# A change to a kernel

A Trainium2 kernel in raw Bass for eight cores. Each change is traced through the code before it is run; then its result is given, and at the end why.

## The inputs

From the reference program:

~~~python
kernel_name = 'mk_macaron_d2_jaxref_r4_1ac6cd'
~~~

The reference program's inputs, by name, type and shape, before any split over the cores:

~~~text
L0_attn_x: float32 [2, 2048, 256]
L0_attn_norm1_w: float32 [256]
L0_attn_norm2_w: float32 [256]
L0_attn_in_proj_w: float32 [1280, 256]
L0_attn_out_proj_w: float32 [256, 256]
L0_attn_fc_w: float32 [1024, 256]
L0_attn_proj_w: float32 [256, 1024]
L0_ffn_gamma: float32 [256]
L0_ffn_beta: float32 [256]
L0_ffn_w_q: float32 [2048, 256]
L0_ffn_keys: float32 [8, 64, 2, 128]
L0_ffn_key_in: float32 [4096, 256]
L0_ffn_key_out: float32 [4096, 256]
L1_attn_wq: float32 [16, 256, 16]
L1_attn_bq: float32 [16, 1, 16]
L1_attn_wk: float32 [16, 256, 16]
L1_attn_bk: float32 [16, 1, 16]
L1_attn_wv: float32 [16, 256, 16]
L1_attn_bv: float32 [16, 1, 16]
L1_attn_wo: float32 [256, 256]
L1_attn_bo: float32 [256]
L1_ffn_gate_W: float32 [256, 8]
L1_ffn_gate_b: float32 [8]
L1_ffn_expert_W: float32 [8, 256, 256]
L1_ffn_expert_b: float32 [8, 256]
~~~

## The kernel

This version passes the check below. Parts that the changes do not touch are left out, as marked.

~~~python
from contextlib import ExitStack
import numpy as np
import concourse.bass as bass
from concourse import mybir
F32 = mybir.dt.float32
F16 = mybir.dt.float16
BF16 = mybir.dt.bfloat16
U32 = mybir.dt.uint32
U16 = mybir.dt.uint16
ALU = mybir.AluOpType
ACT = mybir.ActivationFunctionType
AX_X = mybir.AxisListType.X
P = 128
D = 256
DH = D // P
LN_EPS = 1e-5
def wait_count(eng, sem, count):
    if count > 0:
        eng.wait_ge(sem, count)
# ... lines 20 to 23 left out
class Chip:
# ... lines 25 to 34 left out
    def sb(self, name, shape, dt=F32):
        return self.stack.enter_context(self.nc.sbuf_tensor(f"{self.name}_{name}", shape, dt))
    def ps(self, name, shape, dt=F32):
        return self.stack.enter_context(self.nc.psum_tensor(f"{self.name}_{name}", shape, dt))
    def sem(self, name):
        self.sems.append(self.nc.alloc_semaphore(name=f"{self.name}_{name}"))
        return self.sems[-1]
# ... lines 42 to 53 left out
def row_statistics(c, st, NT, mean, rstd, var_eps=None, x=None, x_in=None):
    Q = NT // 4
    w = [c.sb(f"rows_w{i}", [P, NT]) for i in range(4)]
# ... lines 57 to 61 left out
    def statistics(dve):
        for t in range(NT if x_in is not None else 0):
# ... lines 64 to 67 left out
        m0, v0, m1, v1 = (st[:, 0:NT, k] for k in (1, 2, 4, 5))
        dve.tensor_tensor(w[0][:], m0, m1, ALU.add)
        dve.tensor_tensor(w[1][:], m0, m1, ALU.subtract)
# ... lines 71 to 97 left out
def peer_ffn(nc, name, x, st, ident, ident16, NALL, NT, w, yT_dram, keys_dram, x_in=None):
    gamma, beta, w_q, keysT, key_inT, key_out = w
    H, K, NK, KD = 8, 8, 64, 128
    NE = NK * NK
    NJ = NE // P
    JG = 4
    NG = NJ // JG
    HK = H * K
    S = 2 * H * NK
    HM = P // 4
    MQ = P // 2 // NG
    WS = 4096.0
    KS = 64.0
    PS = 16.0
    RING = 4
    LAG = 3
    LEAD = 4
    with Chip(nc, name) as c:
        SPLIT_KEYS = x_in is not None
        keyin = c.sb("keyin", [P, 2, DH * NE], F16)
        keyout = c.sb("keyout", [P, 2, NJ * D], F16)
        wcp = c.sb("wcp", [P, 2, DH, S], F16)
        shift = c.sb("shift", [P, S], F16)
        shift_rows = c.sb("shift_rows", [P, P], F16)
        RT = LEAD + 1
        yTp = c.sb("yTp", [P, RT, 2, DH, P], F16)
        y_in = [c.sem(f"y_in{k}") for k in range(RT)]
        def load_y(sp, u):
            sp.dma_start(yTp[:, u % RT].rearrange("p q h n -> p (q h n)"), yT_dram[u, :, :]).then_inc(y_in[u % RT], 16)
# ... lines 127 to 132 left out
        KEYS = tuple((buf, which, part) for which, buf in enumerate((keyin, keyout)) for part in range(2))
        with Chip(nc, name + "a") as a:
# ... lines 135 to 141 left out
            yTh = a.sb("yTh", [P, RY, 2, DH, 2, P], F16)
            wc = a.sb("wc", [P, DH, S])
            shift_wide, shift_high = a.sb("shift_wide", [P, S]), a.sb("shift_high", [P, S], F16)
# ... lines 145 to 152 left out
            psT = a.ps("psT", [P, RY, 512])
            psW = a.ps("psW", [P, 2, 512])
# ... lines 155 to 165 left out
            KEPT = NT // 2
# ... lines 167 to 184 left out
            with nc.Block() as block:
# ... lines 186 to 205 left out
                def key_rest(dve, i):
                    dve.wait_ge(key_high, i + 1)
                    dve.scalar_tensor_tensor(out=piece_of(keyin, 1, i), in0=raw[:, i % RAW, :], scalar=KS,
                                             in1=piece_of(keyin, 0, i), op0=ALU.mult, op1=ALU.subtract
                                             ).then_inc(keys_low, 1)
                @block.gpsimd
                def _(pool):
# ... lines 213 to 215 left out
                    for i in range(PAIRS):
                        if i < KEPT:
                            pool.wait_ge(yT_ready, i + 1)
                            pool.tensor_tensor(yTh[:, i % RY, 1], yT[:, i % RY], yTh[:, i % RY, 0], ALU.subtract
                                               ).then_inc(y_low, 1)
                @block.vector
                def _(dve):
                    statistics(dve)
                    def y_pair(i, k):
                        wait_count(dve, transposed, i - RY + 1)
                        for a in range(2):
                            t = 2 * i + a
                            ins = dve.tensor_scalar(y[:, i % RY, a, :], tile_of(x, t), mean[:, one(t)], rstd[:, one(t)],
                                                    ALU.subtract, ALU.mult)
# ... lines 230 to 259 left out
                    dve.tensor_tensor(xbias[:], gb[:, 1, :], rt[:], ALU.subtract)
                    dve.tensor_scalar(xscale[:], xscale[:], KS, None, ALU.mult)
# ... lines 262 to 264 left out
                    for h in range(DH):
                        dve.wait_ge(scaled_high, h + 1)
                        dve.scalar_tensor_tensor(out=wcp[:, 1, h, :], in0=wc[:, h, :], scalar=xscale[:, h:h + 1],
                                                 in1=wcp[:, 0, h, :], op0=ALU.mult, op1=ALU.subtract)
                    dve.wait_ge(shift_copied, 2)
                    dve.tensor_tensor(shift[:], shift_wide[:], shift_high[:], ALU.subtract)
# ... lines 271 to 306 left out
                def _(act):
                    root(act)
                    def yT_pair(i, k):
# ... lines 310 to 313 left out
                        if i < KEPT:
                            act.activation(yTh[:, i % RY, 0].rearrange("p h a n -> p (h a n)"), psT[:, i % RY, :], ACT.Copy)
                        act.activation(yT[:, i % RY].rearrange("p h a n -> p (h a n)"), psT[:, i % RY, :], ACT.Copy
                                       ).then_inc(yT_ready, 1)
                        if SPLIT_KEYS:
                            act.wait_ge(keys_in[i % RAW], 16 * (i // RAW + 1))
                            act.activation(piece_of(keyin, 0, i), raw[:, i % RAW, :], ACT.Copy, scale=KS
# ... lines 321 to 323 left out
                    for n, pairs in enumerate(FOLDS):
                        pairs_of(act, FOLDS[n - 1] if n else 2, pairs, yT_pair)
                        act.wait_ge(folded, n + 1)
                        act.activation(wc[:, n // 2, (n % 2) * 512:(n % 2 + 1) * 512], psW[:, n % 2, :],
                                       ACT.Copy).then_inc(fold_copied, 1)
# ... lines 329 to 332 left out
                    for h in range(DH):
                        act.activation(wcp[:, 0, h, :], wc[:, h, :], ACT.Identity, scale=xscale[:, h:h + 1]
                                       ).then_inc(scaled_high, 1)
                    for n in range(2):
                        act.wait_ge(shift_done, n + 1)
                        act.activation(shift_high[:, n * 512:(n + 1) * 512], psW[:, n, :], ACT.Copy, scale=KS)
                        act.activation(shift_wide[:, n * 512:(n + 1) * 512], psW[:, n, :], ACT.Copy, scale=KS
                                       ).then_inc(shift_copied, 1)
        with Chip(nc, name + "b") as b:
# ... lines 342 to 344 left out
            topf = b.sb("topf", [P, K, 2 * H], F16)
            pairs = b.sb("pairs", [P, H * K * K])
            pair = pairs[:].rearrange("p (h a b) -> p h a b", h=H, a=K)
            hot = pairs[:].bitcast(F16).rearrange("p (k n) -> p k n", k=K)
# ... lines 349 to 351 left out
            ixy = b.sb("ixy", [P, 2, HK], F16)
            upper = b.sb("upper", [P, 2, HK], F16)
# ... lines 354 to 359 left out
            cat = b.sb("cat", [P, NC, 2, HK], F16)
            catT = b.sb("catT", [P, 2, NC, P // 2], F16)
            iota8 = b.sb("iota8", [P, K, 2 * HK], U16)
            MI = 4
            MB = HM // MI
            iota64 = b.sb("iota64", [P, NK, MI], F16)
            left = b.sb("left", [P, 2, MB, P, MI], F16)
            right = b.sb("right", [P, 2, 2, MB, 2 * NJ, MI], F16)
# ... lines 368 to 377 stand in the diff
            expo_ready, ex_ready, cat_ready, cat_turned, catT_ready = (
                b.sem(n) for n in ("expo_ready", "ex_ready", "cat_ready", "cat_turned", "catT_ready"))
# ... lines 380 to 386 stand in the diff
            SPLITS = {(-LEAD, NG - 1): 4, (1 - LEAD, 0): 2, (1 - LEAD, 1): 2, (1 - LEAD, 2): 2,
                      (2 - LEAD, 0): 3, (2 - LEAD, 1): 3}
            assert sum(SPLITS.values()) == PIECES and JG * P == PIECE
            def splits(t, g):
                first = sum(n for at, n in SPLITS.items() if at < (t, g))
                return range(first, first + SPLITS.get((t, g), 0) if SPLIT_KEYS else first)
            def run(eng, step):
                for t in range(-LEAD, NT):
# ... lines 395 to 400 stand in the diff
                    pool.iota(iota8[:], [[1, K], [0, 2 * HK]], base=0, channel_multiplier=0)
                    pool.iota(iota64[:], [[1, NK], [0, MI]], base=0, channel_multiplier=0,
                              allow_small_or_imprecise_dtypes=True).then_inc(consts, 1)
                    def step(t, i, k=None):
                        for g in range(NG):
                            for i in splits(t, g):
                                pool.wait_ge(out_high, i + 1)
                                pool.tensor_tensor(piece_of(keyout, 1, i), G[:, i % RING, :], piece_of(keyout, 0, i),
                                                   ALU.subtract).then_inc(out_low, 1)
                    run(pool, step)
                @block.sync
                def _(sp):
                    def load_out_keys(i):
                        wait_count(sp, out_low, i - RING + 1)
                        src = key_out.rearrange("(c j) d -> c (j d)", j=NJ)
                        sp.dma_start(G[:, i % RING, :], src[:, i * PIECE:(i + 1) * PIECE]).then_inc(out_in[i % RING], 16)
                    def step(t, i, k=None):
                        k = t % 2 if k is None else k
                        u = t + LEAD
                        if has(u) and u >= LEAD:
                            wait_count(sp, o_done, NG * (u - RT + 1))
# ... lines 422 to 434 left out
                def _(pe):
                    PASSES = ((0, 0), (0, 1), (1, 0))
                    def experts(t, g, k, i):
                        if g == 0:
# ... lines 439 to 463 stand in the diff
                    def build(u, q):
                        h = q // (NG // 2)
                        pe.wait_ge(factors_ready, 2 * u + h + 1)
                        wait_count(pe, A_ready, NG * u + q - 1)
                        for n in range(MQ):
                            mb, mi = divmod((q * MQ + n) % HM, MI)
# ... lines 470 to 473 left out
                    def similarities(u, s):
                        pe.wait_ge(y_in[u % RT], 16 * (u // RT + 1))
                        wait_count(pe, sim_copied, 2 * u + s)
                        cols = slice(s * 512, (s + 1) * 512)
                        for h in range(DH):
                            for n, (wp, yp) in enumerate(PASSES):
                                pe.matmul(psS[:], yTp[:, u % RT, yp, h, :], wcp[:, wp, h, cols],
                                          start=(h == 0 and n == 0), stop=False)
                        pe.matmul(psS[:], shift_rows[:], shift[:, cols], start=False, stop=True).then_inc(sims_done, 1)
                    def turn(u):
                        pe.wait_ge(cat_ready, u + 1)
                        wait_count(pe, catT_ready, u)
                        for n in range(NC):
                            mm = pe.transpose(psI[:, n * P:(n + 1) * P], cat[:, n, :, :].rearrange("p s n -> p (s n)"),
                                              ident16[:])
                        mm.then_inc(cat_turned, 1)
                    def step(t, i, k=None):
                        k = t % 2 if k is None else k
                        for g in range(NG):
                            if has(t):
                                experts(t, g, k, i)
                            if g == 1 and has(t + 2):
                                turn(t + 2)
# ... lines 497 to 510 stand in the diff
                        for i in splits(t, g):
                            act.wait_ge(out_in[i % RING], 16 * (i // RING + 1))
                            act.activation(piece_of(keyout, 0, i), G[:, i % RING, :], ACT.Copy, scale=KS)
                            act.activation(G[:, i % RING, :], G[:, i % RING, :], ACT.Copy, scale=KS).then_inc(out_high, 1)
# ... lines 515 to 537 stand in the diff
                                wait_count(act, factors_ready, 2 * v - 2)
                                for s in range(2):
                                    src = psI[64 * s:64 * s + 64, 0:NC * P].rearrange("p (n s m) -> p n s m", n=NC, s=2)
                                    ins = act.activation(catT[64 * s:64 * s + 64, k, :, :], src[:, :, s, :], ACT.Copy)
                                ins.then_inc(catT_ready, 1)
                            if has(t + 1):
                                act.wait_ge(built, NG * (t + 1) + g + 1)
                                wait_count(act, prod_ready, NG * t)
                                dst = A[:, 1 - k, :, :].rearrange("p j (s m) -> p j s m", s=2)[:, :, :, g * MQ:(g + 1) * MQ]
                                src = psA[:, g % 2, :].rearrange("p (m s j) -> p j s m", s=2, j=NJ)
                                act.activation(dst, src, ACT.Copy, scale=PS / WS).then_inc(A_ready, 1)
                            if g == 6 and has(t + 3):
                                act.wait_ge(expo_ready, t + 4)
                                act.activation(ex[:], expo[:], ACT.Exp, scale=1 / KS).then_inc(ex_ready, 1)
                            if g in (4, 6) and has(u):
                                half = g // 6
                                act.wait_ge(sims_done, 2 * u + half + 1)
                                wait_count(act, sim_used, u)
# ... lines 556 to 561 stand in the diff
                    def product(t, g, k):
# ... lines 563 to 575 stand in the diff
                        def row(n):
                            return catT[:, k, n, ms].rearrange("p (b i) -> p b i", i=MI).unsqueeze(2).broadcast_to([P, MB, NK, MI])
                        if stage == 0:
                            dve.wait_ge(catT_ready, u + 1)
                            wait_count(dve, built, NG * (u - 1) + (NG // 2) * (h + 1))
# ... lines 581 to 590 left out
                    def picks(u, g):
# ... lines 592 to 608 left out
                        elif g == 3:
                            dve.drain()
                            dve.tensor_tensor(expo[:], best[:], best[:, 0:1, :].broadcast_to([P, K, H]),
                                              ALU.subtract).then_inc(expo_ready, 1)
# ... lines 613 to 625 left out
                        elif g == 6:
# ... lines 627 to 633 left out
                            dve.tensor_scalar(upper[:, 1, :], ixy[:, 1, :], float(NJ), 1.0, ALU.is_ge, ALU.subtract)
                        else:
# ... lines 636 to 648 left out
                                op0=ALU.mult, op1=ALU.mult)
                            weighted(wt[:].rearrange("p (k h) -> p k h", h=H))
                            for n in range(2):
                                weighted(cat[:, 3, n, :].rearrange("p (k h) -> p k h", h=H))
                            dve.tensor_scalar(cat[:, 1, :, :], cat[:, 0, :, :], -float(NK), None, ALU.add)
# ... lines 654 to 671 stand in the diff
                                factors(t + 2, 0, 3, k)
                            if has(t):
                                product(t, g, k)
                            if g < 3 and has(t + 1):
                                factors(t + 1, 1, g, 1 - k)
                            if 4 <= g < 7 and has(t + 2):
                                factors(t + 2, 0, g - 4, k)
                            if g == LAG + 2 and (has(t - 1) or has(t + 3)):
                                dve.drain()
                                if has(t - 1):
# ... lines 682 to 695 stand in the diff
    gate_w, gate_b, expert_w, expert_b = w
    E, KTOP = 8, 2
    SCORE_EPS, W_MIN = 1e-4, 0.1
    KS = 512.0
    PASSES = ((0, 0), (0, 1), (1, 0))
    GT = 4
    NGR = NT // GT
    DUOS = 2 * E // 2
    with Chip(nc, name) as c:
        mean, rstd = c.sb("mean", [P, NT]), c.sb("rstd", [P, NT])
        ew = c.sb("ew", [P, DH, E * D])
        ewp = c.sb("ewp", [P, 2, DH, E * D], F16)
# ... lines 708 to 714 left out
        yTp = c.sb("yTp", [P, 2, 2, GT, DH, P], F16)
# ... lines 716 to 727 left out
        psY = c.ps("psY", [P, 2, 2, 512])
        psT = c.ps("psT", [P, 512])
        psL = c.ps("psL", [P, 512])
        psG = c.ps("psG", [P, 512])
        psB = c.ps("psB", [P, 512])
        w_in, consts = c.sem("w_in"), c.sem("consts")
        y_ready, turned, turn_copied = c.sem("y_ready"), c.sem("turned"), c.sem("turn_copied")
        w_high, w_split, parts_ready = c.sem("w_high"), c.sem("w_split"), c.sem("parts_ready")
# ... lines 736 to 745 left out
        def has(n):
            return 0 <= n < NGR
# ... lines 748 to 760 left out
        _, statistics, root = row_statistics(c, st, NT, mean, rstd)
        with nc.Block() as block:
            @block.gpsimd
            def _(pool):
                pool.iota(iota[:], [[1, E]], base=0, channel_multiplier=0).then_inc(consts, 1)
                def step(n, k):
                    for half in range(2 if has(n + 1) else 0):
                        pool.wait_ge(turn_copied, turns_before(n + 1) + half + 1)
                        tiles = slice(2 * half, 2 * half + 2)
                        pool.tensor_tensor(yTp[:, 1 - k, 1, tiles, :, :], yT[:, 1 - k, tiles, :, :],
                                           yTp[:, 1 - k, 0, tiles, :, :], ALU.subtract).then_inc(parts_ready, 1)
# ... lines 772 to 784 left out
            def _(pe):
# ... lines 786 to 822 left out
                def duo(n, u, k):
# ... lines 824 to 826 left out
                    if ep == 0:
                        pe.wait_ge(parts_ready, 2 * n + tp + 1)
                    wait_count(pe, duo_used, DUOS * n + u - 1)
                    for a in range(2):
                        for h in range(DH):
                            for q, (yp, wp) in enumerate(PASSES):
                                mm = pe.matmul(psY[:, u % 2, a, :], yTp[:, k, yp, 2 * tp + a, h, :],
# ... lines 834 to 852 left out
            def _(act):
                root(act)
                def copy_tiles(n, half, k):
                    act.wait_ge(turned, turns_before(n) + half + 1)
                    tiles = slice(2 * half, 2 * half + 2)
                    act.activation(yT[:, k, tiles, :, :].rearrange("p a h n -> p (a h n)"), psT[:], ACT.Copy)
                    act.activation(yTp[:, k, 0, tiles, :, :].rearrange("p a h n -> p (a h n)"), psT[:], ACT.Copy
                                   ).then_inc(turn_copied, 1)
                def copy_comb(n):
                    act.wait_ge(turned, turns_of_comb(n) + 1)
                    wait_count(act, bias_done, 2 * n)
                    act.activation(combT[:].rearrange("e a n -> e (a n)"), psT[0:E, :], ACT.Copy
                                   ).then_inc(turn_copied, 1)
                def step(n, k):
# ... lines 867 to 869 left out
                    if n == -1:
                        act.wait_ge(w_in, 16 * (3 + DH))
                        for h in range(DH):
                            act.activation(ewp[:, 0, h, :], ew[:, h, :], ACT.Copy, scale=KS).then_inc(w_high, 1)
# ... lines 874 to 883 left out
            def _(dve):
                statistics(dve)
                def normalise(n):
                    wait_count(dve, turned, turns_before(n - 1) + 2 if n > 0 else 0)
                    for a in range(GT):
                        t = GT * n + a
                        ins = dve.tensor_scalar(y[:, a, :], tile_of(x, t), mean[:, one(t)], rstd[:, one(t)],
                                                ALU.subtract, ALU.mult)
                    ins.then_inc(y_ready, 1)
                def route_scores(n):
# ... lines 894 to 898 left out
                    dve.tensor_tensor(diff[:], score[:], big[:].unsqueeze(2).broadcast_to([P, GT, E]), ALU.subtract
                                      ).then_inc(diff_ready, 1)
                def route_weights(n, k, piece):
# ... lines 902 to 917 left out
                    else:
# ... lines 919 to 923 left out
                        dve.tensor_scalar(prob[:], prob[:], W_MIN, 0.5 / KTOP / KS, ALU.max, ALU.mult)
# ... lines 925 to 931 left out
                def combine(n, u, k):
                    ep, tp = u % (E // 2), u // (E // 2)
                    for q in range(2):
                        e = 2 * ep + q
                        dve.drain()
                        if q == 0:
                            dve.wait_ge(duo_done, DUOS * n + u + 1)
                        for a in range(2):
                            ta = 2 * tp + a
                            xt = tile_of(x, GT * n + ta)
                            ins = dve.scalar_tensor_tensor(out=xt, in0=psY[:, u % 2, a, q * D:(q + 1) * D],
                                                           scalar=comb[:, k, ta, e:e + 1], in1=xt,
                                                           op0=ALU.mult, op1=ALU.add)
                    ins.then_inc(duo_used, 1)
                def add_bias(n, half):
# ... lines 947 to 949 left out
                    xt = x[:, t:t + 2, :].rearrange("p a n -> p (a n)")
                    dve.tensor_tensor(xt, psB[:], xt, ALU.add).then_inc(bias_added, 1)
                dve.wait_ge(consts, 1)
                def step(n, k):
                    if n == -1:
                        normalise(0)
                        for h in range(DH):
                            dve.wait_ge(w_high, h + 1)
                            dve.scalar_tensor_tensor(out=ewp[:, 1, h, :], in0=ew[:, h, :], scalar=KS, in1=ewp[:, 0, h, :],
                                                     op0=ALU.mult, op1=ALU.subtract).then_inc(w_split, 1)
                        dve.tensor_scalar(eb[:], eb[:], KS, None, ALU.mult).then_inc(w_split, 1)
                    for u in range(DUOS):
                        if has(n):
                            combine(n, u, k)
# ... lines 964 to 986 left out
def recurrent_block(nc, name, x, st, ident, NT, SEQ, w):
# ... lines 988 to 992 left out
    NS = NT // GT
# ... lines 994 to 997 left out
    KS = 512.0
# ... lines 999 to 1001 left out
    with Chip(nc, name) as c:
        mean, rstd, var_eps = c.sb("mean", [P, NT]), c.sb("rstd", [P, NT]), c.sb("var_eps", [P, NT])
# ... lines 1004 to 1011 left out
        wip = c.sb("wip", [P, 2, DH, PARTS * D], F16)
        wfp = c.sb("wfp", [P, 2, DH, F], F16)
        wpp = c.sb("wpp", [P, 2, MF, D], F16)
        n1, n2 = c.sb("n1", [P, DH]), c.sb("n2", [P, DH])
        scale1 = c.sb("scale1", [P, NT])
        t1, t2, t3 = c.sb("t1", [P, NT]), c.sb("t2", [P, NT]), c.sb("t3", [P, NT])
# ... lines 1018 to 1023 left out
        h1p = c.sb("h1p", [P, 2, DH, SEG], F16)
# ... lines 1025 to 1037 left out
        h2p = c.sb("h2p", [P, 2, DH, SEG], F16)
        hidp = c.sb("hidp", [P, 2, MF, SEG], F16)
        PR = 3
        psR = c.ps("psR", [P, PR, 512])
        psT = c.ps("psT", [P, 512])
        psX = c.ps("psX", [P, 2, 512])
        psM = c.ps("psM", [P, 2, 512])
# ... lines 1045 to 1059 left out
        def before(n, uses):
            return sum(uses(e) for e in range(-2, n))
        def proj_base(n):
            return before(n, lambda e: TILES_P * runs(e + 1) + MF * runs(e - 1) + DH * runs(e))
# ... lines 1064 to 1067 left out
        def turns_h1(n):
            return before(n, lambda e: 2 * runs(e - 1) + 2 * runs(e + 2))
# ... lines 1070 to 1079 left out
        _, statistics, root = row_statistics(c, st, NT, mean, rstd, var_eps)
        with nc.Block() as block:
            @block.gpsimd
            def _(pool):
# ... lines 1084 to 1100 left out
                def low_turned(src, parts, base, done):
                    for half in range(2):
                        cols = slice(2 * half * P, 2 * (half + 1) * P)
                        pool.wait_ge(turn_copied, base + half + 1)
                        pool.tensor_tensor(parts[:, 1, :, cols], src[:, :, cols], parts[:, 0, :, cols], ALU.subtract
                                           ).then_inc(done, 1)
                def step(n, k):
                    if runs(n + 2):
                        low_turned(h1T, h1p, turns_h1(n), h1_parts)
                    if runs(n - 1):
                        low_turned(h2T, h2p, turns_h2(n), h2_parts)
                        for m in range(MF):
                            pool.wait_ge(hid_high, MF * (n - 1) + m + 1)
                            pool.tensor_tensor(hidp[:, 1, m, :], hid[:, m, :], hidp[:, 0, m, :], ALU.subtract
# ... lines 1115 to 1120 left out
            def _(pe):
# ... lines 1122 to 1143 left out
                def step(n, k):
                    if runs(n - 1):
                        pe.wait_ge(mixed_ready, n)
                        wait_count(pe, x1_ready, n - 1)
                        for t in range(GT):
                            for hh in range(DH):
                                mm = pe.matmul(psX[:, t // 2, (t % 2) * D:(t % 2 + 1) * D],
# ... lines 1151 to 1153 left out
                    if runs(n + 1):
# ... lines 1155 to 1157 left out
                        for m in range(TILES_P):
                            at = proj_base(n) + m
                            wait_count(pe, emptied, at - PR + 1)
                            for hh in range(DH):
                                for e, (wpart, hpart) in enumerate(PASSES):
                                    mm = pe.matmul(psR[:, at % PR, :], wip[:, wpart, hh, m * P:(m + 1) * P],
# ... lines 1164 to 1169 left out
                    if runs(n):
                        pe.wait_ge(qq_ready, n + 1)
                        for hh in range(DH):
                            at = rms_base(n) + hh
                            wait_count(pe, emptied, at - PR + 1)
                            pe.matmul(psR[:, at % PR, :], heads[:], qq[:, hh, :], start=True, stop=True
# ... lines 1176 to 1186 left out
                    if runs(n - 1):
# ... lines 1188 to 1190 left out
                        for m in range(MF):
                            at = fc_base(n) + m
                            wait_count(pe, emptied, at - PR + 1)
                            for hh in range(DH):
                                for e, (wpart, hpart) in enumerate(PASSES):
                                    mm = pe.matmul(psR[:, at % PR, :], wfp[:, wpart, hh, m * P:(m + 1) * P],
# ... lines 1197 to 1201 left out
            def _(act):
# ... lines 1203 to 1206 left out
                def copy_turned(dst, parts, base, half):
# ... lines 1208 to 1210 left out
                    act.activation(dst[:, :, cols], src, ACT.Copy)
                    act.activation(parts[:, 0, :, cols], src, ACT.Copy).then_inc(turn_copied, 1)
                def mean_square(n):
# ... lines 1214 to 1219 left out
                    act.activation(root2[:], ms[:], ACT.Sqrt, bias=r_eps[:], scale=1.0 / D).then_inc(root2_ready, 1)
                def hid_parts_high(n, m):
                    act.wait_ge(emptied, fc_base(n) + m + 1)
                    act.activation(hidp[:, 0, m, :], hid[:, m, :], ACT.Copy).then_inc(hid_high, 1)
                def step(n, k):
                    if runs(n + 1):
                        wait_count(act, mixed_ready, n)
                        for m in range(TILES_P):
# ... lines 1228 to 1233 left out
                            if part in "qv":
                                ins = act.activation(dst, src, ACT.Copy, scale=1 / KS)
# ... lines 1236 to 1254 left out
                    if runs(n - 1):
# ... lines 1256 to 1260 left out
                        for m in range(MF):
                            act.wait_ge(filled, fc_base(n) + m + 1)
                            act.activation(hid[:, m, :], psR[:, (fc_base(n) + m) % PR, :], ACT.Silu, scale=1 / KS).then_inc(emptied, 1)
# ... lines 1264 to 1266 left out
                    if n in (-2, -1):
                        for e, (w, parts) in enumerate(SPLIT):
                            if (e == 0) == (n == -2):
                                act.wait_ge(w_scaled, min(e + 1, 2))
                                act.activation(parts[:, 0, :, :], w, ACT.Copy, scale=KS).then_inc(w_high, 1)
                run(act, step)
            @block.vector
            def _(dve):
# ... lines 1275 to 1394 left out
                def split_rest(e):
                    w, parts = SPLIT[e]
                    dve.wait_ge(w_high, e + 1)
                    dve.scalar_tensor_tensor(out=parts[:, 1, :, :], in0=w, scalar=KS, in1=parts[:, 0, :, :],
                                             op0=ALU.mult, op1=ALU.subtract).then_inc(weights_ready, 1)
# ... lines 1400 to 1426 left out
def attention(nc, name, x, st, ident, identb, NB, NOWN, w, q_dram, k_dram, max_dram):
    wqk, bqk, wv, bv, woT, bo = w
    NH, HD = 16, 16
    NT = NB + NOWN
# ... lines 1431 to 1438 left out
    SCALE = float(1.0 / np.sqrt(HD))
    KB = 4
# ... lines 1441 to 1443 left out
    NG = NT // GT
    NGK = NB // GT
    HEADS_M = P // HD
    assert NB == KB * ST and SQ == 512 and GT * P == 512
    with Chip(nc, name) as c:
        vaug = c.sb("vaug", [P, NH, NB, HD + 1])
        att = c.sb("att", [P, NH, ST, HD])
        with Chip(nc, name + "a") as a:
# ... lines 1452 to 1474 left out
            with nc.Block() as block:
# ... lines 1476 to 1479 left out
                def _(sp):
                    loads(sp)
                    for g in range(NG):
                        sp.wait_ge(split_ready, g + 1)
                        dst, at = (k_dram, g * 512) if g < NGK else (q_dram, 0)
# ... lines 1485 to 1489 left out
                    for k in range(2):
                        sp.wait_ge(stored[k], 16 * 3 * DH * len(range(k, NG, 2)))
# ... lines 1492 to 1580 left out
        LEAD = 2
        RQ = LEAD + 3
        RP = 4
        with Chip(nc, name + "b") as u_:
# ... lines 1585 to 1599 left out
            psO = u_.ps("psO", [P, 512])
# ... lines 1601 to 1606 left out
            LAG = 2
# ... lines 1608 to 1618 left out
            with nc.Block() as block:
# ... lines 1620 to 1651 left out
                def _(pe):
# ... lines 1653 to 1662 left out
                    def by_key(n, t, kb):
                        at = NB * n + KB * t + kb
                        if t == 0 and kb == 0:
                            pe.wait_ge(m_in, 16 * (n + 1))
                        wait_count(pe, exp_ready, at - 2)
# ... lines 1668 to 1708 left out
                def _(act):
                    for n in steps:
                        for t in range(ST):
                            if runs(n):
                                wait_count(act, pv_done, ST * n + t - RP + 1)
                                for kb in range(KB):
                                    at = NB * n + KB * t + kb
                                    act.wait_ge(keys_done, at + 1)
                                    act.activation(pt[:, (ST * n + t) % RP, kb, :], psE[:, at % 3, :], ACT.Exp,
                                                   scale=SCALE).then_inc(exp_ready, 1)
                            if t == 1 and runs(n - 1):
                                act.wait_ge(pv_done, ST * n)
                                wait_count(act, o_turned, n - 1)
                                act.activation(oS[:], psO[:], ACT.Copy).then_inc(o_copied, 1)
                @block.vector
                def _(dve):
                    dve.wait_ge(consts, 1)
                    part_of = lambda j: mcat[:, j * ST:(j + 1) * ST]
                    def maxima(v):
# ... lines 1728 to 1738 left out
                        dve.tensor_tensor(part_of(2), mr[:], part_of(1), ALU.subtract).then_inc(m_ready, 1)
# ... lines 1740 to 1765 left out
        with Chip(nc, name + "c") as o:
# ... lines 1767 to 1773 left out
            with nc.Block() as block:
# ... lines 1775 to 1779 left out
                def _(dve):
# ... lines 1781 to 1787 left out
                    for t in range(ST):
                        dve.wait_ge(projected, t + 1)
                        xt = x[:, NB + t, :]
                        dve.tensor_tensor(xt, psY[:, t % 2, 0:D], xt, ALU.add).then_inc(added, 1)
# ... lines 1792 to 1859 left out
def build(nc, a, out, q_dram, k_dram, max_dram, yT_dram, keys_dram):
    tokens = out.rearrange("(t p) d -> p t d", p=P)
    x_in = a["x"].rearrange("(t p) d -> p t d", p=P)
    NALL, NB, NOWN = x_in.shape[1], SEQ // P, tokens.shape[1]
# ... lines 1864 to 1867 left out
    with Chip(nc, "all") as c:
        x, st = c.sb("x", [P, NALL, D]), c.sb("st", [P, NALL, 6])
        ident, ident16, identb = c.sb("ident", [P, P]), c.sb("ident16", [P, P], F16), c.sb("identb", [P, P], BF16)
# ... lines 1871 to 1880 left out
def kernel(L0_attn_x, L0_attn_norm1_w, L0_attn_norm2_w, L0_attn_in_proj_w, L0_attn_out_proj_w, L0_attn_fc_w,
# ... lines 1882 to 1899 left out
    B, S, _ = L0_attn_x.shape
# ... lines 1901 to 1903 left out
    for core in range(CORES):
# ... lines 1905 to 1913 left out
    q_dram = nc.dram_tensor("q_scratch", (16, 3, D // 16, own), BF16, kind="Internal").ap()
    k_dram = nc.dram_tensor("k_scratch", (16, 3, D // 16, S), BF16, kind="Internal").ap()
# ... lines 1916 to 1921 left out
~~~

## The check

Each version is built for the chip and then run in the instruction-level simulator with its race detector on. The run must end, and the outputs must be finite and agree with the reference within bounds. A version can fail by a data race, a semaphore race, a deadlock, NaN or inf, wrong values, a read of memory that it has not written, or a refusal by the build. The simulator fills memory that was never written with NaN and refuses most reads of bytes that still belong to an earlier tile.

## Change 1, to the kernel above

~~~diff
--- before.py
+++ after.py
@@ -368,10 +368,12 @@
             A = b.sb("A", [P, 2, NJ, P])
             G = b.sb("G", [P, RING, JG * P])
             GP = b.sb("GP", [P, RING, 2, JG * P], F16)
-            psO = b.ps("psO", [P, 2, 512])
+            neg_ident = b.sb("neg_ident", [P, P], F16)
+            BANKS = 3
+            psO = b.ps("psO", [P, BANKS, 512])
             psA = b.ps("psA", [P, 2, 512])
             psS = b.ps("psS", [P, 512])
-            psX = b.ps("psX", [P, 2, 512])
+            psX = b.ps("psX", [P, 512])
             psI = b.ps("psI", [P, 1024], F16)
             sims_done, sim_copied, sim_used = (
                 b.sem(n) for n in ("sims_done", "sim_copied", "sim_used"))
@@ -380,7 +382,8 @@
             factors_ready, built, A_ready = b.sem("factors_ready"), b.sem("built"), b.sem("A_ready")
             o_done, gelu_done, prod_ready, prod_used, x_added = (
                 b.sem(n) for n in ("o_done", "gelu_done", "prod_ready", "prod_used", "x_added"))
-            high_ready, parts_ready = b.sem("high_ready"), b.sem("parts_ready")
+            high_ready, rest_ready, parts_ready = b.sem("high_ready"), b.sem("rest_ready"), b.sem("parts_ready")
+            neg_ready = b.sem("neg_ready")
             consts = b.sem("consts")
             out_in = [b.sem(f"out_in{k}") for k in range(RING)]
             out_high, out_low = b.sem("out_high"), b.sem("out_low")
@@ -395,6 +398,10 @@
                     step(t, t // 2)
             def has(t):
                 return 0 <= t < NT
+            def bank(t, g):
+                return psO[:, (NG * t + g) % BANKS, :]
+            def before(t, g, back):
+                return divmod(NG * t + g - back, NG)
             with nc.Block() as block:
                 @block.gpsimd
                 def _(pool):
@@ -439,25 +446,31 @@
                             pe.wait_ge(y_in[t % RT], 16 * (t // RT + 1))
                         if t == 0 and g == 0 and not SPLIT_KEYS:
                             pe.wait_ge(keys_there, 16 * len(KEYS))
-                        wait_count(pe, gelu_done, NG * t + g - 1)
+                        wait_count(pe, parts_ready, NG * t + g + 1 - BANKS)
                         for j in range(JG):
                             for h in range(DH):
                                 at = h * NE + (g * JG + j) * P
                                 for n, (kp, yp) in enumerate(PASSES):
-                                    mm = pe.matmul(psO[:, g % 2, j * P:(j + 1) * P], keyin[:, kp, at:at + P],
-                                                   yTp[:, t % RT, yp, h, :], start=(h == 0 and n == 0),
-                                                   stop=(h == DH - 1 and n == 2))
+                                    mm = pe.matmul(bank(t, g)[:, j * P:(j + 1) * P], keyin[:, kp, at:at + P],
+                                                   yTp[:, t % RT, yp, h, :], start=(j == 0 and h == 0 and n == 0),
+                                                   stop=False, skip_group_check=True)
                         mm.then_inc(o_done, 1)
-                    def combine(t, g, k):
+                    def subtract(t, g):
+                        if t == 0 and g == 0:
+                            pe.wait_ge(neg_ready, 1)
+                        pe.wait_ge(high_ready, NG * t + g + 1)
+                        pe.matmul(bank(t, g), neg_ident[:], GP[:, g % RING, 0, :], start=False, stop=True,
+                                  skip_group_check=True).then_inc(rest_ready, 1)
+                    def combine(t, g):
                         pe.wait_ge(parts_ready, NG * t + g + 1)
                         if t == 0 and g == 0 and SPLIT_KEYS:
                             pe.wait_ge(out_low, PIECES)
                         if g == 0:
-                            wait_count(pe, x_added, t - 1)
+                            wait_count(pe, x_added, t)
                         for j in range(JG):
                             jj = g * JG + j
                             for n, (gp, kp) in enumerate(PASSES):
-                                mm = pe.matmul(psX[:, k, 0:D], GP[:, g % RING, gp, j * P:(j + 1) * P],
+                                mm = pe.matmul(psX[:, 0:D], GP[:, g % RING, gp, j * P:(j + 1) * P],
                                                keyout[:, kp, jj * D:(jj + 1) * D],
                                                start=(jj == 0 and n == 0), stop=(jj == NJ - 1 and n == 2))
                         mm.then_inc(prod_used, 1)
@@ -497,14 +510,17 @@
                             if has(t + 1):
                                 build(t + 1, g)
                             if g >= LAG and has(t):
-                                combine(t, g - LAG, k)
+                                combine(t, g - LAG)
                             if g < LAG and has(t - 1):
-                                combine(t - 1, NG - LAG + g, 1 - k)
+                                combine(t - 1, NG - LAG + g)
                             if g in (3, 5) and has(t + LEAD):
                                 similarities(t + LEAD, g // 5)
+                            if has(before(t, g, 1)[0]):
+                                subtract(*before(t, g, 1))
                     run(pe, step)
+                    subtract(NT - 1, NG - 1)
                     for g in range(NG - LAG, NG):
-                        combine(NT - 1, g, 1)
+                        combine(NT - 1, g)
                 @block.scalar
                 def _(act):
                     def split_high(t, g):
@@ -515,23 +531,26 @@
                     def high(t, g):
                         act.wait_ge(prod_ready, NG * t + g + 1)
                         wait_count(act, prod_used, NG * t + g - RING + 1)
-                        act.activation(GP[:, g % RING, 0, :], G[:, g % RING, :], ACT.Copy).then_inc(high_ready, 1)
+                        act.activation(GP[:, g % RING, 0, :], bank(t, g), ACT.Copy).then_inc(high_ready, 1)
+                    def low(t, g):
+                        act.wait_ge(rest_ready, NG * t + g + 1)
+                        act.activation(GP[:, g % RING, 1, :], bank(t, g), ACT.Copy).then_inc(parts_ready, 1)
                     def step(t, i, k=None):
                         k = t % 2 if k is None else k
                         u = t + LEAD
                         for g in range(NG):
                             split_high(t, g)
+                            if has(before(t, g, 2)[0]):
+                                low(*before(t, g, 2))
                             if t == 0 and g == 0 and SPLIT_KEYS:
                                 act.wait_ge(out_low, PIECES)
                             if has(t):
                                 act.wait_ge(o_done, NG * t + g + 1)
-                                wait_count(act, parts_ready, NG * t + g - RING + 1)
-                                act.activation(G[:, g % RING, :], psO[:, g % 2, :], ACT.Gelu, scale=1 / KS
+                                wait_count(act, prod_ready, NG * t + g - RING + 1)
+                                act.activation(G[:, g % RING, :], bank(t, g), ACT.Gelu, scale=1 / KS
                                                ).then_inc(gelu_done, 1)
-                            if g > 0 and has(t):
-                                high(t, g - 1)
-                            if g == 0 and has(t - 1):
-                                high(t - 1, NG - 1)
+                            if has(before(t, g, 1)[0]):
+                                high(*before(t, g, 1))
                             if g == 2 and has(t + 2):
                                 v = t + 2
                                 act.wait_ge(cat_turned, v + 1)
@@ -556,6 +575,8 @@
                                 act.activation(sim[:, half * 512:(half + 1) * 512], psS[:], ACT.Copy).then_inc(sim_copied, 1)
                     run(act, step)
                     high(NT - 1, NG - 1)
+                    low(NT - 1, NG - 2)
+                    low(NT - 1, NG - 1)
                 @block.vector
                 def _(dve):
                     flat = lambda ap: ap.rearrange("p h k -> p (h k)")
@@ -563,13 +584,9 @@
                         dve.wait_ge(gelu_done, NG * t + g + 1)
                         if g == 0:
                             dve.wait_ge(A_ready, NG * t + NG)
-                        dve.tensor_tensor(G[:, g % RING, :], G[:, g % RING, :],
+                        dve.tensor_tensor(bank(t, g), G[:, g % RING, :],
                                           A[:, k, g * JG:(g + 1) * JG, :].rearrange("p j n -> p (j n)"),
                                           ALU.mult).then_inc(prod_ready, 1)
-                    def low(t, g):
-                        dve.wait_ge(high_ready, NG * t + g + 1)
-                        dve.tensor_tensor(GP[:, g % RING, 1, :], G[:, g % RING, :], GP[:, g % RING, 0, :], ALU.subtract
-                                          ).then_inc(parts_ready, 1)
                     def factors(u, h, stage, k):
                         ms = slice(h * HM, (h + 1) * HM)
                         count = iota64[:].unsqueeze(1).broadcast_to([P, MB, NK, MI])
@@ -654,18 +671,18 @@
                             dve.drain()
                             dve.tensor_tensor(cat[:, 4, :, :], twice(wt[:]), cat[:, 3, :, :], ALU.subtract
                                               ).then_inc(cat_ready, 1)
-                    def add_x(t, k):
+                    def add_x(t):
                         dve.wait_ge(prod_used, NG * t + NG)
                         xt = tile_of(x, t)
-                        dve.scalar_tensor_tensor(out=xt, in0=psX[:, k, 0:D], scalar=0.5 / (PS * KS), in1=xt,
+                        dve.scalar_tensor_tensor(out=xt, in0=psX[:, 0:D], scalar=0.5 / (PS * KS), in1=xt,
                                                  op0=ALU.mult, op1=ALU.add).then_inc(x_added, 1)
                     def row_stats(t):
                         dve.bn_stats(st[:, t, :], x[:, t, :])
                     def step(t, i, k=None):
                         k = t % 2 if k is None else k
                         for g in range(NG):
-                            if g == LAG + 1 and has(t - 1):
-                                add_x(t - 1, 1 - k)
+                            if g == LAG and has(t - 1):
+                                add_x(t - 1)
                             if g == 3 and has(t + 1):
                                 factors(t + 1, 1, 3, 1 - k)
                             if g == 7 and has(t + 2):
@@ -682,14 +699,10 @@
                                     row_stats(t - 1)
                             if has(t + 3):
                                 picks(t + 3, g)
-                            if g > 0 and has(t):
-                                low(t, g - 1)
-                            if g == 0 and has(t - 1):
-                                low(t - 1, NG - 1)
+                    dve.tensor_scalar(neg_ident[:], ident16[:], -1.0, None, ALU.mult).then_inc(neg_ready, 1)
                     dve.wait_ge(consts, 1)
                     run(dve, step)
-                    low(NT - 1, NG - 1)
-                    add_x(NT - 1, 1)
+                    add_x(NT - 1)
                     dve.drain()
                     row_stats(NT - 1)
 def moe_ffn(nc, name, x, st, ident, NT, w, tokens=None, x_stored=None):
~~~

### Trace

1. The diff in order.
   - Allocations: `neg_ident` [128,128] F16 is new (256 B per partition). `psO` grows from 2 to 3 banks and `psX` shrinks from 2 to 1.
   - Semaphores: `rest_ready` and `neg_ready` are new.
   - Helpers: `bank(t,g)` is bank (8t+g)%3, and `before` steps back in the flat index.
   - PE: `experts` waits on `parts_ready`, has one start per bank and `stop=False`. `subtract` is new. `combine` loses `k` and waits for `x_added` ≥ t.
   - ACT: `high` reads the bank, `low` moves here, and gelu waits on `prod_ready`.
   - DVE: `product` writes the bank, `low` is gone, `add_x` moves from g=4 to g=3, and `neg_ident` is built before `consts`.
   - Tails: `subtract`, two `low` calls and `add_x` are changed to match.

2. PSUM room. `psO` 3, `psA` 2, `psS` 1, `psX` 1 and `psI` 1 (1024 × 2 B = 2048 B) make 8 banks, all of PSUM. The old sum was 2+2+1+2+1 = 8. It fits. SBUF grows by 256 B, and its total cannot be formed because allocations are left out.

3. Constants. NE = 4096, NJ = 32, JG = 4, NG = 8, RING = 4, LAG = 3. Let f = 8t+g. One bank receives 4 × 128 = 512 fp32 columns, exactly 2 KiB.

4. Does one start per bank give right sums? It is set for `j == 0 and h == 0 and n == 0`. The Trainium skill's PSUM page says this clears the written bits of the whole bank on the quadrants written. With M = 128 that is all four. For j=1..3 the first matmul finds clear bits and overwrites, and the other five add. Columns are disjoint. After `experts(t,g)` all 512 columns have their bits set.

5. Does `subtract` add onto the product, or overwrite it? DVE writes `G*A` into the bank, which changes no bits. The bits are still set from step 4, and no other start touches this bank before `low`. The matmul with `start=False` therefore adds: `neg_ident.T @ GP0` is -GP0, exact from F16 into fp32. The bank holds product minus high, which the old DVE `low` computed. The value is right. The seed is nonzero, but the bits are known to be set, so that page's warning about seeds does not bite.

6. Who writes `neg_ident`, and when? `dve.tensor_scalar(neg_ident[:], ident16[:], -1.0, ...)` runs first on DVE and increments `neg_ready`. PE waits for 1 before its first use, in `subtract(0,0)`. `ident16` is passed in and was already used by `turn`. An F16 SBUF-to-SBUF operation is legal on DVE.

7. Bank life by hand.
   - f=0, bank 0: `experts` sends `o_done` 1, gelu reads and sends `gelu_done` 1, and `product` waits for 1, writes and sends `prod_ready` 1. `high` waits for 1, reads and sends `high_ready` 1. `subtract` waits for 1 and sends `rest_ready` 1. `low` waits for 1, reads and sends `parts_ready` 1.
   - f=3, the next use of bank 0: `experts` waits for `parts_ready` ≥ 3+1-3 = 1, which is `low(0,0)`.
   - f=20, bank 2: it waits for 18, which is `low` of f=17, also bank 2.
   
   Each pair of engines on one bank is chained, so no collision is left between ACT, DVE and PE.

8. Was dropping PE's `gelu_done` wait harmful? `low` of f-3 comes after gelu and `product` of f-3, so the `parts_ready` wait covers both.

9. `G` slots. gelu of f writes slot f%4 after `prod_ready` ≥ f-3, so product f-4 has read the slot. `high` no longer reads `G`, so product is the last reader. For f=4 the wait is 1. Key splitting also uses `G`, and ACT keeps `act.wait_ge(out_low, PIECES)` ahead of the first gelu.

10. `GP` slots. `high` of f waits for `prod_used` ≥ f-3, so combine f-4 is finished. `subtract` of f-4 came earlier on PE, and the TensorE page says matmuls complete in program order. `low` writes plane 1 later on ACT, behind that same wait. `combine` waits for `parts_ready` ≥ f+1, which implies both halves. It closes.

11. Can PE, ACT and DVE wait in a circle? In iteration f, PE runs `experts(f)`, build, `combine(f-3)`, then `subtract(f-1)`. ACT runs `low(f-2)`, gelu(f), `high(f-1)`, then the other copies.
    - `experts(f)` needs `low(f-3)`, from ACT iteration f-1. That needs `subtract(f-3)`, from PE iteration f-2.
    - `combine(f-3)` needs the same `low`.
    - `subtract(f-1)` needs `high(f-1)`, which follows gelu(f), which needs `experts(f)`, issued earlier in the same PE iteration.
    - `high(f-1)` needs product f-1 and `prod_used` ≥ f-4, which is combine f-5 in PE iteration f-2.
    
    Every edge goes back or to an earlier place in the same iteration.

12. The other waits near these. ACT's A copy needs `build(t+1,g)`, which stands before `subtract` on PE. The `cat_turned` wait at g=2 needs `turn` at PE g=1, also before `subtract`. The copy at g=4 needs `similarities` at PE g=3. `build(t+1,4)` needs the factors finished at DVE (t,3). None needs a later iteration.

13. Single `psX`. `combine(t-1,7)` runs at PE (t,2) and brings `prod_used` to 8t. `add_x(t-1)` at DVE (t,3) waits for 8(t-1)+8 = 8t. `combine(t,0)` at PE (t,3) waits for `x_added` ≥ t, which is that `add_x`. For t=1 that is `prod_used` 8, then `x_added` 1, then the start that clears the bank. DVE reaches (t,3) after product (t,2), which needs only gelu (t,2) and not PE (t,3). The factors stage 0 at DVE (t,0) waits for `built` 8t+8, met during tile t-1. There is neither a circle nor an overwrite. At t=0, count 0 means no wait on a fresh bank.

14. `add_x` then `row_stats`. The statistics run at g=5 after `dve.drain()`, two groups after `add_x`. The order holds.

15. A on reuse. ACT overwrites `A[:, 1-k]` after `prod_ready` ≥ 8t, which covers all products of tile t-1. `product` still sends that count after reading A.

16. Ends. For t<0 `before` gives negative tiles and `has` is false. With L = 8NT-1, the loop ends with PE `subtract(L-1)`, ACT `high(L-1)` and `low(L-2)`. The ACT tail does `high(L)`, `low(L-1)`, `low(L)`. The PE tail does `subtract(L)`, then combines L-2, L-1 and L. `high(L)` needs `prod_used` ≥ L-3, which is combine L-4 inside the loop. `add_x(NT-1)` waits for 8NT. Counts match.

17. Operands. `product` has two SBUF inputs and fp32 PSUM output. `high` and `low` read fp32 PSUM into F16 SBUF. `subtract` is F16 × F16 over N = 512 in one bank. All are legal. ACT reads the bank while its group has no stop. The PSUM page allows a synchronised read in mid-group and gives `last_mm` no effect. How the check treats `skip_group_check` is not printed.

18. Weighing. No fault was found. The riskiest new access is PE accumulating onto a bank that DVE wrote. It is closed for order by `pe.wait_ge(high_ready, NG * t + g + 1)` and for value by the bits that `experts` set. What remains is the unseen SBUF total and the group check. The forecast is a pass.

Verdict before the run: it passes the check (chance of passing: 88 in 100).

### Result

The version passed the check. It also gave the right result on a Trainium2 chip.

## Why change 1 passed

A near version failed with a data race:

~~~text
PsumBankConflict: PSUM bank conflict (core 0): DVE READ(peer0b_psX) and the earlier PE WRITE(peer0b_psX) both use PSUM bank 6, partitions 0-31, and nothing orders them: the earlier instruction is PE instruction #976 and engine DVE is only synchronized with PE instructions through #888.
Prior Instruction I-1837 :  PE Matmult out=[dt.float32@peer0b_psX_set+256:[[512, 128], [1, 256]]] in=[dt.float16@peer0_keyout_set+1792:[[16384, 128], [1, 256]], dt.float16@peer0b_GP_set+1920:[[4096, 128], [1, 128]]] start_tensor_calc=False stop_tensor_calc=False tile_size=(128, 128) tile_position=(0, 0)  update:S[peer0b_prod_used]++1
[cut]
~~~

From that version to this one (the hunks that bear on the fault; 3 others are left out):

~~~diff
--- before.py
+++ after.py
@@ -374,5 +374,5 @@
             psA = b.ps("psA", [P, 2, 512])
             psS = b.ps("psS", [P, 512])
-            psX = b.ps("psX", [P, 2, D])
+            psX = b.ps("psX", [P, 512])
             psI = b.ps("psI", [P, 1024], F16)
             sims_done, sim_copied, sim_used = (
@@ -462,14 +462,14 @@
                         pe.matmul(bank(t, g), neg_ident[:], GP[:, g % RING, 0, :], start=False, stop=True,
                                   skip_group_check=True).then_inc(rest_ready, 1)
-                    def combine(t, g, k):
+                    def combine(t, g):
                         pe.wait_ge(parts_ready, NG * t + g + 1)
                         if t == 0 and g == 0 and SPLIT_KEYS:
                             pe.wait_ge(out_low, PIECES)
                         if g == 0:
-                            wait_count(pe, x_added, t - 1)
+                            wait_count(pe, x_added, t)
                         for j in range(JG):
                             jj = g * JG + j
                             for n, (gp, kp) in enumerate(PASSES):
-                                mm = pe.matmul(psX[:, k, 0:D], GP[:, g % RING, gp, j * P:(j + 1) * P],
+                                mm = pe.matmul(psX[:, 0:D], GP[:, g % RING, gp, j * P:(j + 1) * P],
                                                keyout[:, kp, jj * D:(jj + 1) * D],
                                                start=(jj == 0 and n == 0), stop=(jj == NJ - 1 and n == 2))
@@ -672,8 +672,8 @@
                             dve.tensor_tensor(cat[:, 4, :, :], twice(wt[:]), cat[:, 3, :, :], ALU.subtract
                                               ).then_inc(cat_ready, 1)
-                    def add_x(t, k):
+                    def add_x(t):
                         dve.wait_ge(prod_used, NG * t + NG)
                         xt = tile_of(x, t)
-                        dve.scalar_tensor_tensor(out=xt, in0=psX[:, k, 0:D], scalar=0.5 / (PS * KS), in1=xt,
+                        dve.scalar_tensor_tensor(out=xt, in0=psX[:, 0:D], scalar=0.5 / (PS * KS), in1=xt,
                                                  op0=ALU.mult, op1=ALU.add).then_inc(x_added, 1)
                     def row_stats(t):
@@ -682,6 +682,6 @@
                         k = t % 2 if k is None else k
                         for g in range(NG):
-                            if g == LAG + 1 and has(t - 1):
-                                add_x(t - 1, 1 - k)
+                            if g == LAG and has(t - 1):
+                                add_x(t - 1)
                             if g == 3 and has(t + 1):
                                 factors(t + 1, 1, 3, 1 - k)
~~~

The change could most easily have broken at `psX`, cut from two banks to one. DVE reads tile t-1's sum from it, while PE starts tile t's sum in it.

`wait_count(pe, x_added, t)` in `combine` keeps these apart. PE cannot start tile t before `add_x(t-1)` has finished, and `add_x(t-1)` waits for `prod_used` at 8t. Moving `add_x` from g=4 to g=3 puts it in the group where PE issues `combine(t, 0)`.

The near version declared `psX` as `[P, 2, D]`. That is 2 × 256 × 4 = 2048 bytes, so both halves lay in one bank, yet it kept `wait_count(pe, x_added, t - 1)`. The named PE write has `psX` offset 256, `keyout` offset 1792 and `GP` offset 1920. That is half 1, jj=7, the last matmul of `combine(t, 1)` for an odd tile t, most likely tile 1. The DVE read must be in `add_x`, the only DVE code printed that reads `psX`. It is likely `add_x(0)` on half 0, which waited only for `prod_used` 8.

The deciding rule, from the message and the skill's PSUM page, is that two engines may not use one bank and quadrant unordered, even at disjoint columns. The kernel before the change kept the same wait of t-1, protected by `[P, 2, 512]`, one bank per half.

The trace in hindsight. The forecast was right. Step 13 decided it: `prod_used` 8t, then `x_added` t, then the start that clears the bank, with `add_x` at g=3. The near version's message confirms that this is where an order is needed. Steps 4 and 5 rightly closed the other risk, PE accumulating onto what DVE wrote.



The result settles two doubts left open in steps 2, 17 and 18: the unseen SBUF total fits, and the check accepts `skip_group_check` with a read before the stop. The chip run, reported separately, also gave the right result, which supports the accumulation onto the DVE-written bank there.

To carry over. When a double-buffered PSUM tensor is shrunk, count its bytes per bank. If both halves fall in one 2 KiB bank, check that the writer waits for the previous tile's reader, not the one before it, and that the reader is issued early enough for that wait to be met.
